# A change to a kernel

A Trainium2 kernel in raw Bass. Each change is traced through the code before it is run; then its result is given, and at the end why.

## The inputs

From the reference program:

~~~python
kernel_name = 'mk_decoder_postln_d2_seqx_r4_6eb10c'
~~~

The reference program's inputs, by name, type and shape:

~~~text
x: float32 [8, 256, 256]
ctx_1024: float32 [8, 256, 256]
fside_BxSxS2_0: float32 [8, 256, 256]
mask_BxS2_bf1: bool [8, 256]
mask_BxSxS2_ik1: int32 [8, 256, 256]
L0_attn_W: float32 [768, 256]
L0_attn_b: float32 [768]
L0_xattn_Wq: float32 [256, 256]
L0_xattn_Wk: float32 [256, 256]
L0_xattn_Wv: float32 [256, 256]
L0_xattn_Wo: float32 [256, 256]
L0_xattn_bo: float32 [256]
L0_xattn_g1: float32 [256]
L0_xattn_b1: float32 [256]
L0_xattn_g2: float32 [256]
L0_xattn_b2: float32 [256]
L0_ffn_n1_w: float32 [256]
L0_ffn_n2_w: float32 [256]
L0_ffn_wq: float32 [256, 256]
L0_ffn_wk: float32 [256, 256]
L0_ffn_wv: float32 [256, 256]
L0_ffn_wo: float32 [256, 256]
L0_ffn_qn_w: float32 [16]
L0_ffn_kn_w: float32 [16]
L0_ffn_gate_w: float32 [4, 256]
L0_ffn_e0_up: float32 [512, 256]
L0_ffn_e0_down: float32 [256, 512]
L0_ffn_e1_w1: float32 [512, 256]
L0_ffn_e1_w2: float32 [512, 256]
L0_ffn_e1_down: float32 [256, 512]
L0_ffn_e2_l1: float32 [512, 256]
L0_ffn_e2_l2: float32 [512, 512]
L0_ffn_e2_l3: float32 [512, 512]
L0_ffn_e2_l4: float32 [256, 512]
L0_ffn_e3_down: float32 [256, 256]
L0_ffn_e3_up: float32 [512, 256]
L0_ffn_e3_out: float32 [256, 512]
L1_attn_ln_w: float32 [256]
L1_attn_ln_b: float32 [256]
L1_attn_Wq: float32 [256, 256]
L1_attn_bq: float32 [256]
L1_attn_Wk: float32 [256, 256]
L1_attn_bk: float32 [256]
L1_attn_Wv: float32 [256, 256]
L1_attn_bv: float32 [256]
L1_attn_Wo: float32 [256, 256]
L1_attn_bo: float32 [256]
L1_xattn_wq_k: float32 [256, 256]
L1_xattn_wq_b: float32 [256]
L1_xattn_wk_k: float32 [256, 256]
L1_xattn_wk_b: float32 [256]
L1_xattn_wv_k: float32 [256, 256]
L1_xattn_wv_b: float32 [256]
L1_xattn_wo_k: float32 [256, 256]
L1_xattn_wo_b: float32 [256]
L1_ffn_wg: float32 [256, 8]
L1_ffn_w1: float32 [8, 256, 1024]
L1_ffn_b1: float32 [8, 1024]
L1_ffn_w2: float32 [8, 1024, 256]
L1_ffn_b2: float32 [8, 256]
~~~

## The kernel

This version passes the check below. Parts that the changes do not touch are left out, as marked.

~~~python
from contextlib import ExitStack
import numpy as np
import concourse.bass as bass
from concourse import mybir
F32 = mybir.dt.float32
BF16 = mybir.dt.bfloat16
I32 = mybir.dt.int32
U32 = mybir.dt.uint32
U8 = mybir.dt.uint8
ALU = mybir.AluOpType
ACT = mybir.ActivationFunctionType
AX = mybir.AxisListType
P = 128
B, S, C = 8, 256, 256
H, D = 16, 16
CC = C // P
# ... lines 17 to 20 left out
HID = 512
# ... lines 22 to 27 left out
SHIFT = 3
# ... lines 29 to 31 left out
class Signal:
    def __init__(self, name, sem, known, step=1):
        self.name, self.sem, self.known, self.step, self.count = name, sem, known, step, 0
    def __call__(self, *label):
        self.count += self.step
        assert self.known["pass"] or not label or (self.name, label) not in self.known, label
        self.known[self.name, label] = self.count
        return self.sem, self.step
    def at(self, *label):
        assert not self.known["pass"] or (self.name, label) in self.known, (self.name, label)
        return self.sem, self.known.get((self.name, label), self.step)
def build(nc, t, known):
    outer = ExitStack()
    with outer:
        x5_dram = nc.dram_tensor("x5_rows", [B * S, C], F32, kind="Internal").ap()
        slots_dram = nc.dram_tensor("slot_rows", [E1 * CAP, C], F32, kind="Internal").ap()
        expert_dram = nc.dram_tensor("expert_rows", [E1 * CAP, C], F32, kind="Internal").ap()
        with ExitStack() as ctx:
            attention_layers(nc, ctx, t, known, x5_dram)
        with ExitStack() as ctx:
# ... lines 52 to 114 stand in the diff
    order += attend(1, 4, between(0, 4))
    for _, steps in sorted(between(1, 4).items()):
        order += steps
    return order
def attention_layers(nc, ctx, t, known, x5_dram):
    def sb(name, shape, dt=F32):
        return ctx.enter_context(nc.sbuf_tensor(name, shape, dt))
    work = []
    def signal(name, step=1):
        sem = ctx.enter_context(nc.semaphore(name))
        work.append(sem)
        return Signal(name, sem, known, step)
    ident = sb("ident", [P, P])
    ident_b = sb("ident_b", [P, P], BF16)
    causal_q = sb("causal_q", [P, P], BF16)
    causal_k = sb("causal_k", [P, P], BF16)
    rope_swap = sb("rope_swap", [P, P])
    head_ones = sb("head_ones", [P, P])
    rope_cos = sb("rope_cos", [P, S])
# ... lines 134 to 145 left out
    l2 = sb("l2", [P, 4, HID])
    l3 = sb("l3", [P, 4, HID])
# ... lines 148 to 150 left out
    gate = sb("gate", [P, CC, 4])
# ... lines 152 to 155 left out
    T = [sb(f"t{s}", [P, TT, C]) for s in range(STREAMS)]
    QK = [sb(f"qk{s}", [P, 2, CC, S]) for s in range(STREAMS)]
    SP = [sb(f"split{s}", [P, 6, CC * S], BF16) for s in range(STREAMS)]
    QKS = [sb(f"stack{s}", [ROWS + SHIFT, H // 2, 2, 2, S], BF16) for s in range(STREAMS)]
    V = [sb(f"v{s}", [P, TT, H, 32]) for s in range(STREAMS)]
    GP = [sb(f"gp{s}", [P, TT, S]) for s in range(STREAMS)]
    NQ = [sb(f"nq{s}", [P, TT, S], BF16) for s in range(STREAMS)]
    NK = [sb(f"nk{s}", [P, TT, S], BF16) for s in range(STREAMS)]
    PR = sb("probs", [P, 5, 2, TT, S])
    HIDDEN = [PR[:, k, :, :, :].rearrange("p a b c -> p (a b) c") for k in range(5)]
    m_u8 = [sb(f"m_u8{s}", [P, TT], U8) for s in range(STREAMS)]
    mr_u8 = [sb(f"mr_u8{s}", [1, S], U8) for s in range(STREAMS)]
    m_col = [sb(f"m_col{s}", [P, TT]) for s in range(STREAMS)]
    m_row = [sb(f"m_row{s}", [1, S], BF16) for s in range(STREAMS)]
    ST = [sb(f"st{s}", [P, TT, 6]) for s in range(STREAMS)]
    MV = [sb(f"mv{s}", [P, TT, 2]) for s in range(STREAMS)]
    VE = [sb(f"ve{s}", [P, 2, TT]) for s in range(STREAMS)]
    RSTD = [sb(f"rstd{s}", [P, 2, TT]) for s in range(STREAMS)]
    MX = [sb(f"mx{s}", [P, H, TT]) for s in range(STREAMS)]
    MB = [sb(f"max_parts{s}", [P, TT, 2, SHIFT, H // 2], BF16) for s in range(STREAMS)]
    MT = [sb(f"mT{s}", [SHIFT * H, S], BF16) for s in range(STREAMS)]
    RS = [sb(f"rs{s}", [P, TT, H]) for s in range(STREAMS)]
    GT = [sb(f"gt{s}", [P, 10, TT, 4]) for s in range(STREAMS)]
# ... lines 179 to 185 stand in the diff
    act_read = signal("act_read")
    dve_read = signal("dve_read")
    exped = signal("exped")
    maxed = signal("maxed")
    dve_step = signal("dve_step")
    act_step = signal("act_step")
    pool_step = signal("pool_step")
    dve_chain = signal("dve_chain")
    pool_chain = signal("pool_chain")
    x_in = [signal(f"x_in{s}", 16) for s in range(STREAMS)]
    mask_in = [signal(f"mask_in{s}", 16) for s in range(STREAMS)]
    ctx_in = [signal(f"ctx_in{s}", 16) for s in range(STREAMS)]
    group_in = [signal(f"group_in{s}", 16) for s in range(STREAMS)]
    stack_in = [signal(f"stack_in{s}", 16) for s in range(STREAMS)]
    shift_in = [signal(f"shift_in{s}", 16) for s in range(STREAMS)]
    x_out = signal("x_out", 16)
    consts_in = ctx.enter_context(nc.semaphore("consts_in"))
    weights_in = [ctx.enter_context(nc.semaphore(f"weights_in{l}")) for l in range(LAYERS + 1)]
# ... lines 204 to 223 left out
    CONSTS = [(ident, "ident"), (rope_swap, "rope_swap"), (head_ones, "head_ones"), (rope_cos, "rope_cos"),
              (rope_sin, "rope_sin"), (cols, "cols"), (rows, "rows"), (gate, "gate"), (prefer, "prefer")]
    EXPERTS = [(up0, "up0"), (l1, "l1"), (l2, "l2"), (downs, "downs"), (down3, "down3"), (l3, "l3"), (up3, "up3"),
               (up1a, "up1a"), (up1b, "up1b")]
    with nc.Block() as block:
        @block.sync
        def _(sp):
# ... lines 231 to 244 left out
        def _(pool):
# ... lines 246 to 250 left out
        def _(dve):
# ... lines 252 to 268 left out
    def bank_of(*label):
        return BANK[known.get(("bank", label), 0)]
    def slot_of(*label):
        return SLOT[known.get(("slot", label), 0)]
    def mixing(s, l, p):
        return mixed.at(s, l, p) if p % 2 == 0 else bank_filled.at("o", s, l, p // 2)
    READER = {"T": act_read, "TC": act_read, "q": act_read, "k": act_read, "neg": act_read, "o": act_read,
              "y": dve_read, "yT": act_read, "w": dve_read, "gate": dve_read, "e0": act_read, "e1a": act_read,
              "e1b": dve_read, "e2a": act_read, "e2b": act_read, "e2c": act_read, "e3a": act_read, "e3b": act_read,
              "down": dve_read}
    def reader(label):
        kind, s, l = label[:3]
        if kind in ("q2", "k2"):
            return act_read if l == 2 else dve_read
        if kind == "v":
            return dve_read if l in VROW else act_read
        return READER[kind]
    @block.tensor
    def _(pe):
# ... lines 288 to 297 stand in the diff
            known["bank", label] = at
            return BANK[at]
        def slot(phase, *label):
            k = turns["slot"] % 2
            turns["slot"] += 1
            if last_in_slot[k] is not None:
                was, lab = last_in_slot[k]
                pe.wait_ge(*(maxed if was == "max" else exped).at(*lab))
            last_in_slot[k] = (phase, label)
            known["slot", (phase, *label)] = k
            return SLOT[k]
        def transposes(label, src):
            ps = bank(*label)
            for c in range(CC):
                for tt in range(TT):
                    mm = pe.transpose(ps[:, c, tt * P:(tt + 1) * P], src[:, tt, c * P:(c + 1) * P], ident[:, :])
            mm.then_inc(*bank_filled(*label))
        def turn(s, l):
# ... lines 316 to 324 left out
        def source(s, l):
            if l == 1:
                pe.wait_ge(*act_read.at("TC", s, 0))
# ... lines 328 to 332 left out
        def project(kind, s, l, w, src):
            ps = bank(kind, s, l)
            for co in range(CC):
                for ci in range(CC):
                    mm = pe.matmul(ps[:, co, :], proj[:, w, ci, co * P:(co + 1) * P], src[:, ci, :],
                                   start=ci == 0, stop=ci == CC - 1)
            mm.then_inc(*bank_filled(kind, s, l))
        def project_rows(kind, s, l, w, src):
            ps = bank(kind, s, l)
            for tt in range(TT):
                for ci in range(CC):
                    mm = pe.matmul(ps[:, tt, :], src[:, ci, tt * P:(tt + 1) * P], proj[:, w, ci, :],
                                   start=ci == 0, stop=ci == CC - 1)
            mm.then_inc(*bank_filled(kind, s, l))
        def project_again(s, l):
            for n, kind in enumerate(("q", "k")):
                if l == 2:
                    pe.wait_ge(*act_step.at("sq" + kind, s))
                else:
                    pe.wait_ge(*act_read.at(kind, s, l))
                ps = bank(kind + "2", s, l)
# ... lines 354 to 357 left out
                mm.then_inc(*bank_filled(kind + "2", s, l))
# ... lines 359 to 379 left out
        def turn_maxima(s, l):
            ps = bank("neg", s, l)
            out = ps[:, 0, :].bitcast(BF16)
            pe.wait_ge(*dve_step.at("parts", s, l))
# ... lines 384 to 386 left out
            mm.then_inc(*bank_filled("neg", s, l))
        def scores_for_exp(s, l, p):
            ps = slot("exp", s, l, p)
            if p == 0:
                pe.wait_ge(*shift_in[s].at(l, 1))
            for a in range(2):
                h = 2 * p + a
                for kt in range(TT):
                    q0 = kt * P if l in CAUSAL else 0
                    masked = l in CAUSAL or l == 4
                    mm = pe.matmul(ps[:, a, kt, q0:S], keys(s, h)[:, kt * P:(kt + 1) * P],
                                   queries(s, h)[:, q0:S], start=True, stop=not masked)
                    if l in CAUSAL:
                        mm = pe.matmul(ps[:, a, kt, kt * P:(kt + 1) * P], ident_b[:, :], causal_k[:, :],
                                       start=False, stop=True)
                    elif l == 4:
                        mm = pe.matmul(ps[:, a, kt, :], ident_b[:, :], NK[s][:, kt, :], start=False, stop=True)
            mm.then_inc(*slot_filled("exp", s, l, p))
        def mix_values(s, l, p):
# ... lines 406 to 412 stand in the diff
                pe.wait_ge(*pool_step.at("weighted", s, p))
            k = p % 3
# ... lines 415 to 421 stand in the diff
                    for kt in range(TT):
                        mm = pe.matmul(out, V[s][:, kt, h, :], PR[:, 3 + p % 2, a, kt, :], start=False,
                                       stop=kt == TT - 1)
                else:
                    for kt in range(TT):
                        q0 = kt * P if l in CAUSAL else 0
                        mm = pe.matmul(out[:, q0:S], V[s][:, kt, h, :], PR[:, k, a, kt, q0:S],
                                       start=kt == 0, stop=kt == TT - 1)
            if p % 2 == 0:
                mm.then_inc(*mixed(s, l, p))
            else:
                mm.then_inc(*bank_filled("o", s, l, p // 2))
        def turn_outputs(s, l, qt):
            if qt == 0:
                pe.wait_ge(*act_read.at("o", s, l, PAIRS // 2 - 1))
            O = QK[s][:, :, :, :].rearrange("p a b c -> p (a b) c")
            ps = bank("y", s, l, qt)
            for g in range(4):
                mm = pe.transpose(ps[:, g // 2, (g % 2) * P:(g % 2 + 1) * P], O[:, g, qt * P:(qt + 1) * P],
                                  ident[:, :])
            mm.then_inc(*bank_filled("y", s, l, qt))
        def expert(kind, s, w, src, kc, halves=2):
            for half in range(halves):
                ps = bank(kind, s, 2, half)
                for j in range(2):
                    o = (2 * half + j) * P
                    for k in range(kc):
                        mm = pe.matmul(ps[:, j, :], w[:, k, o:o + P], src[:, k, :], start=k == 0, stop=k == kc - 1)
                mm.then_inc(*bank_filled(kind, s, 2, half))
        def expert_down(s, e, src):
            ps = bank("down", s, 2, e)
            for tt in range(TT):
                for k in range(4):
                    mm = pe.matmul(ps[:, tt, 0:KEEP], src[:, k, tt * P:(tt + 1) * P], downs[:, e, k, :],
                                   start=k == 0, stop=k == 3)
            mm.then_inc(*bank_filled("down", s, 2, e))
        with pe.Fori(0, ROUNDS) as i:
            for step, s, l, n in SCHEDULE:
                if step == "T":
                    turn(s, l)
                elif step == "context":
                    turn_context(s)
                elif step == "q":
                    pe.wait_ge(weights_in[l], 16 * (1 + (l > 0)))
                    pe.wait_ge(*act_read.at("T", s, l))
# ... lines 467 to 471 left out
                elif step == "again" and l in (2, 3):
# ... lines 473 to 475 left out
                elif step == "shift":
                    turn_maxima(s, l)
                elif step == "exp":
# ... lines 479 to 483 left out
                elif step == "yT":
                    pe.wait_ge(*dve_read.at("y", s, l, TT - 1))
                    transposes(("yT", s, l), HB[s])
                elif step == "w" and l > 0:
                    pe.wait_ge(*act_read.at("yT", s, l))
                    project_rows("w", s, l, wo(l), HT[s])
                elif step == "gate":
                    pe.wait_ge(weights_in[LAYERS], 16 * len(EXPERTS))
                    pe.wait_ge(*act_read.at("T", s, "f"))
                    ps = bank("gate", s, 2)
                    for tt in range(TT):
                        for ci in range(CC):
                            mm = pe.matmul(ps[:, tt, 0:4], HT[s][:, ci, tt * P:(tt + 1) * P], gate[:, ci, :],
                                           start=ci == 0, stop=ci == CC - 1)
                    mm.then_inc(*bank_filled("gate", s, 2))
                elif step == "e0":
                    expert("e0", s, up0, HT[s], 2)
                elif step == "e2a":
# ... lines 502 to 511 stand in the diff
                    pe.wait_ge(*act_read.at("e3a", s, 2, 0))
                    expert("e3b", s, up3, HIDDEN[4], 2)
                elif step == "e1a":
                    expert("e1a", s, up1a, HT[s], 2)
# ... lines 516 to 523 stand in the diff
    @block.scalar
    def _(act):
        free = {k: None for k in range(5)}
        def take(k, reader_is_through):
            if free[k] is not None:
                act.wait_ge(*free[k])
            free[k] = reader_is_through
        def read_turned(kind, s, l, dst, names):
            act.wait_ge(*bank_filled.at(kind, s, l))
            ps = bank_of(kind, s, l)
            if names is None:
                act.activation(dst[:, :, :], ps[:, :, :], ACT.Copy).then_inc(*act_read(kind, s, l))
                return
            gain, bias = names
            for c in range(CC):
                a = act.activation(dst[:, c, :], ps[:, c, :], ACT.Identity, scale=col(gain, c),
                                   bias=col(bias, c) if bias else 0.0)
            a.then_inc(*act_read(kind, s, l))
        def read_projected(kind, s, l):
            n = "qk".index(kind)
            act.wait_ge(*bank_filled.at(kind, s, l))
            if l == 0:
                act.wait_ge(*pool_step.at("nk", s))
            ps = bank_of(kind, s, l)
            scale = 0.25 if kind == "q" and l != 2 else 1.0
            bias = (QB, KB)[n].get(l)
# ... lines 550 to 553 left out
            if bias is None:
# ... lines 555 to 564 left out
            a.then_inc(*act_read(kind, s, l))
        def exponentials(s, l, p):
            take(p % 3, mixing(s, l, p))
            act.wait_ge(*slot_filled.at("exp", s, l, p))
            ps = slot_of("exp", s, l, p)
# ... lines 570 to 578 left out
        def hidden(kind, s, k, func, through, halves=2):
            take(k, through)
            for half in range(halves):
                act.wait_ge(*bank_filled.at(kind, s, 2, half))
                act.activation(HIDDEN[k][:, 2 * half:2 * half + 2, :], bank_of(kind, s, 2, half)[:, :, :], func)\
                   .then_inc(*act_read(kind, s, 2, half))
        with act.Fori(0, ROUNDS) as i:
            for step, s, l, n in SCHEDULE:
                if step == "T":
                    read_turned("T", s, l, HT[s], GAIN.get(l))
                elif step == "context":
                    read_turned("TC", s, 0, GP[s], ("g2", "b2"))
                elif step in ("q", "k"):
                    read_projected(step, s, l)
                elif step == "v" and l not in VROW:
                    act.wait_ge(*bank_filled.at("v", s, l))
                    for tt in range(TT):
                        a = act.activation(V[s][:, tt, :, 0:D],
                                           bank_of("v", s, l)[:, tt, :].rearrange("p (h d) -> p h d", d=D), ACT.Copy)
                    a.then_inc(*act_read("v", s, l))
                elif step == "again" and l == 2:
                    for k, kind in enumerate(("q", "k")):
                        act.wait_ge(*bank_filled.at(kind + "2", s, l))
                        act.activation((HB, T)[k][s][:, :, :], bank_of(kind + "2", s, l)[:, :, :], ACT.Sqrt,
                                       bias=eps_col[:, :], scale=1.0 / D).then_inc(*act_read(kind + "2", s, l))
                elif step == "shift":
                    act.wait_ge(*bank_filled.at("neg", s, l))
                    src = bank_of("neg", s, l)[:, 0, :].bitcast(BF16)[0:SHIFT * H, 0:S]
                    act.activation(MT[s][:, :], src, ACT.Copy).then_inc(*act_read("neg", s, l))
                elif step == "exp":
                    exponentials(s, l, n)
# ... lines 610 to 635 stand in the diff
        def then(ins):
            ins.then_inc(*dve_chain())
            dve.wait_ge(dve_chain.sem, dve_chain.count)
        def later(ins):
            ins.then_inc(*dve_chain())
            return dve_chain.count
        def read(count):
            dve.wait_ge(dve_chain.sem, count)
        def statistics(s, src, label, mean_square):
            for tt in range(TT):
                a = dve.bn_stats(ST[s][:, tt, :], src[:, tt, :])
            then(a)
            for tt in range(TT):
                a = dve.bn_aggr(MV[s][:, tt, :], ST[s][:, tt, :])
            if mean_square:
                then(a)
                then(dve.tensor_tensor(VE[s][:, 0, :], MV[s][:, :, 0], MV[s][:, :, 0], ALU.mult))
                a = dve.tensor_tensor(MV[s][:, :, 1], VE[s][:, 0, :], MV[s][:, :, 1], ALU.add)
            a.then_inc(*dve_step("stat", *label))
        def centred(s, src, dst, which):
            for tt in range(TT):
                a = dve.tensor_scalar(dst[:, tt, :], src[:, tt, :], MV[s][:, tt, 0:1], RSTD[s][:, which, tt:tt + 1],
                                      ALU.subtract, ALU.mult)
            return a
        def normalise(s, l, after):
            dve.wait_ge(*pool_step.at("rstd", s, l))
            if after in SELF_LN:
                centred(s, T[s], HB[s], 1).then_inc(*dve_step("h", s, after))
                centred(s, T[s], X[s], 0).then_inc(*dve_step("x", s, after))
            else:
                centred(s, T[s], X[s], 0).then_inc(*dve_step("h", s, after))
        def read_values(s, l):
            dve.wait_ge(*bank_filled.at("v", s, l))
            ps = bank_of("v", s, l)
            dve.wait_ge(*pool_step.at("v_zeros" if l == 4 else "v_ones", s))
            for tt in range(TT):
                a = dve.tensor_tensor(V[s][:, tt, :, 0:D], ps[:, tt, :].rearrange("p (h d) -> p h d", d=D),
                                      rows[:, VROW[l], :].rearrange("p (h d) -> p h d", d=D), ALU.add)
            a.then_inc(*dve_read("v", s, l))
        def rotate(s, l):
            for n, kind in enumerate(("q", "k")):
                dve.wait_ge(*bank_filled.at(kind + "2", s, l))
                sin = rope_sin[:, :].unsqueeze(1).to_broadcast([P, CC, S])
                dve.tensor_tensor((HB, T)[n][s][:, :, :], bank_of(kind + "2", s, l)[:, :, :], sin, ALU.mult)\
                   .then_inc(*dve_read(kind + "2", s, l))
            done = []
            for n, kind in enumerate(("q", "k")):
                dve.wait_ge(*dve_read.at(kind + "2", s, l))
                dve.wait_ge(*pool_step.at("cos" + kind, s, l))
                done.append(later(dve.tensor_tensor(QK[s][:, n, :, :], QK[s][:, n, :, :], (HB, T)[n][s][:, :, :],
                                                    ALU.add)))
            return done
        def normalise_heads(s, l):
            inverse, done = [], []
            for n, kind in enumerate(("q", "k")):
                dve.wait_ge(*act_read.at(kind + "2", s, l))
                root = (HB, T)[n][s][:, :, :]
                inverse.append(later(dve.reciprocal(root, root)))
            for n in range(2):
                read(inverse[n])
                done.append(later(dve.tensor_tensor(QK[s][:, n, :, :], QK[s][:, n, :, :], (HB, T)[n][s][:, :, :],
                                                    ALU.mult)))
            return done
        def split(s, l, done):
            full = [QK[s][:, n, :, :].rearrange("p a b -> p (a b)") for n in range(2)]
            part = [[SP[s][:, 3 * n + j, :] for j in range(3)] for n in range(2)]
            if done is None:
                for kind in "qk":
                    dve.wait_ge(*act_read.at(kind, s, l))
# ... lines 705 to 709 left out
            for n in range(2):
                if done is not None:
# ... lines 712 to 720 left out
            a.then_inc(*dve_step("split", s, l))
# ... lines 722 to 730 left out
        def maxima_parts(s, l):
# ... lines 732 to 737 left out
            dve.tensor_scalar(MB[s][:, :, :, 2, :], m, -1.0, None, ALU.mult).then_inc(*dve_step("parts", s, l))
        def outputs(s, l, qt):
            dve.wait_ge(*bank_filled.at("y", s, l, qt))
            ps = bank_of("y", s, l, qt)[:, :, :].rearrange("p a (b e) -> p (a b) e", e=32)
            then(dve.reciprocal(RS[s][:, qt, :].unsqueeze(2), ps[:, :, D:D + 1]))
            dst = HB[s][:, qt, :].rearrange("p (h d) -> p h d", d=D)
            dve.tensor_tensor(dst, ps[:, :, 0:D], RS[s][:, qt, :].unsqueeze(2).to_broadcast([P, H, D]), ALU.mult)\
               .then_inc(*dve_read("y", s, l, qt))
        def residual(s, l):
            t_, x_ = T[s][:, :, :], X[s][:, :, :]
            if l == 0:
                dve.wait_ge(*dve_read.at("y", s, l, TT - 1))
                then(dve.tensor_tensor(t_, x_, HB[s][:, :, :], ALU.add))
                return
            dve.wait_ge(*bank_filled.at("w", s, l))
            ps = bank_of("w", s, l)
            if l == 2:
                dve.tensor_copy(T[s][:, :, 0:SKIP], X[s][:, :, 0:SKIP])
                dve.tensor_tensor(T[s][:, :, SKIP:C], ps[:, :, SKIP:C], X[s][:, :, SKIP:C], ALU.add)\
                   .then_inc(*dve_read("w", s, l))
            else:
                dve.wait_ge(*pool_step.at("xb", s, l))
                dve.tensor_tensor(t_, ps[:, :, :], x_, ALU.add).then_inc(*dve_read("w", s, l))
            dve.wait_ge(*dve_read.at("w", s, l))
        def routing(s):
# ... lines 763 to 765 left out
            dve.wait_ge(*dve_read.at("gate", s, 2))
# ... lines 767 to 787 left out
        def read_gate(s):
            dve.wait_ge(*bank_filled.at("gate", s, 2))
            dve.tensor_scalar(GT[s][:, 2, :, :], bank_of("gate", s, 2)[:, :, 0:4], 3.4028235e38, -3.4028235e38,
                              ALU.min, ALU.max).then_inc(*dve_read("gate", s, 2))
            dve.wait_ge(*dve_read.at("gate", s, 2))
            then(dve.tensor_reduce(GM[s][:, 0, :], GT[s][:, 2, :, :], AX.X, ALU.max))
            dve.tensor_tensor(GT[s][:, 0, :, :], GT[s][:, 2, :, :],
                              GM[s][:, 0, :].unsqueeze(2).to_broadcast([P, TT, 4]), ALU.subtract)\
               .then_inc(*dve_step("gate_sub", s))
        def add_expert(s, e):
            dve.wait_ge(*bank_filled.at("down", s, 2, e))
            ps = bank_of("down", s, 2, e)
            for tt in range(TT):
                acc = T[s][:, tt, SKIP:C]
                a = dve.scalar_tensor_tensor(out=acc, in0=ps[:, tt, 0:KEEP], scalar=GT[s][:, 9, tt, e:e + 1], in1=acc,
                                             op0=ALU.mult, op1=ALU.add)
            a.then_inc(*dve_read("down", s, 2, e))
            dve.wait_ge(*dve_read.at("down", s, 2, e))
        with dve.Fori(0, ROUNDS) as i:
            for step, s, l, n in SCHEDULE:
                if step == "context":
                    dve.wait_ge(*ctx_in[s].at(0))
                    statistics(s, HB[s], (s, "c"), False)
                    dve.wait_ge(*pool_step.at("rstd", s, "c"))
                    centred(s, HB[s], HB[s], 0).then_inc(*dve_step("hc", s))
                elif step == "v" and l in VROW:
                    read_values(s, l)
                elif step == "split":
                    split(s, l, normalise_heads(s, l) if l == 2 else rotate(s, l) if l == 3 else None)
                elif step == "max":
                    maximum(s, l, n)
                elif step == "parts":
                    maxima_parts(s, l)
                elif step == "exp" and l == 4:
                    dve.wait_ge(*exped.at(s, l, n))
                    dve.wait_ge(*group_in[s].at())
                    if n >= 2:
                        dve.wait_ge(*mixing(s, l, n - 2))
                    elif s == 1:
                        dve.wait_ge(*mixing(0, l, PAIRS - 2 + n))
                    dve.tensor_tensor(PR[:, 3 + n % 2, 0, :, :], PR[:, n % 3, 0, :, :], GP[s][:, :, :], ALU.mult)\
                       .then_inc(*dve_step("weighted", s, n))
                elif step == "y":
                    outputs(s, l, n)
                elif step == "w":
                    residual(s, l)
                elif step == "stat":
                    statistics(s, T[s], (s, l), l == 2)
                elif step == "norm" and l == 2:
                    dve.wait_ge(*pool_step.at("rstd", s, 2))
                    for tt in range(TT):
                        a = dve.tensor_scalar(HB[s][:, tt, :], T[s][:, tt, :], RSTD[s][:, 0, tt:tt + 1], None, ALU.mult)
                    a.then_inc(*dve_step("h", s, "f"))
                    dve.wait_ge(*dve_step.at("h", s, "f"))
                    then(dve.tensor_tensor(T[s][:, :, :], T[s][:, :, :], X[s][:, :, :], ALU.add))
                elif step == "norm":
                    normalise(s, l, 3 if l == "f" else l + 1)
                elif step == "gate":
                    read_gate(s)
                elif step == "route":
                    routing(s)
                elif step == "e1b":
# ... lines 850 to 856 stand in the diff
                    add_expert(s, n)
            finish(dve, i)
    @block.gpsimd
    def _(pool):
        def then(ins):
            ins.then_inc(*pool_chain())
            pool.wait_ge(pool_chain.sem, pool_chain.count)
        def inverse_roots(s, l, eps, again=None):
            pool.wait_ge(*dve_step.at("stat", s, l))
            a = pool.tensor_scalar(VE[s][:, 0, :], MV[s][:, :, 1], eps, None, ALU.add)
            n = 1
            if again is not None:
                a = pool.tensor_scalar(VE[s][:, 1, :], MV[s][:, :, 1], 1.0 + again, eps * again, ALU.mult, ALU.add)
                n = 2
            then(a)
            pool.tensor_tensor(RSTD[s][:, 0:n, :], VE[s][:, 0:n, :], neg_half[:, 0:n, :], ALU.pow)\
                .then_inc(*pool_step("rstd", s, l))
        with pool.Fori(0, ROUNDS) as i:
            for s in range(STREAMS):
                pool.memset(V[s][:, :, :, D:32], 1.0).then_inc(*pool_step("v_ones", s))
            for step, s, l, n in SCHEDULE:
                if step == "context":
                    inverse_roots(s, "c", eps_n)
                    pool.wait_ge(*mask_in[s].at("all"))
                    for dst, src in ((NQ[s], QK[s][:, 0, :, :]), (NK[s], QK[s][:, 1, :, :])):
                        a = pool.tensor_scalar(dst[:, :, :], src.bitcast(I32), 1.0e9, -1.0e9, ALU.mult, ALU.add)
# ... lines 883 to 887 left out
                elif step == "stat":
                    if l == 2:
                        inverse_roots(s, l, eps_f)
                    else:
                        inverse_roots(s, l, eps_n, {0: eps_n, 1: eps_f, "f": eps_n}.get(l))
# ... lines 893 to 895 left out
                elif step == "again" and l == 3:
                    for k, kind in enumerate(("q", "k")):
                        pool.wait_ge(*bank_filled.at(kind + "2", s, l))
# ... lines 899 to 901 left out
                elif step == "exp" and l == 4:
# ... lines 903 to 910 left out
                elif step == "split" and l in OROW:
                    pool.wait_ge(*dve_step.at("h" if l == 4 else "x", s, l))
                    pool.wait_ge(*bank_filled.at("T", s, l))
# ... lines 914 to 920 left out
    def _(sp):
        flat = "b p t c -> (b p) t c"
        def stack(s, l):
            sp.wait_ge(*dve_step.at("split", s, l))
# ... lines 925 to 927 left out
        with sp.Fori(0, ROUNDS) as i:
# ... lines 929 to 937 left out
            for step, s, l, n in SCHEDULE:
                at = bass.ds(2 * i + s, 1)
                if step == "split":
                    stack(s, l)
                elif step == "shift":
                    sp.wait_ge(*act_read.at("neg", s, l))
# ... lines 944 to 946 left out
                elif step == "T" and l == 2:
                    sp.wait_ge(*bank_filled.at("v", s, 1))
# ... lines 949 to 962 left out
def routed_mixture(nc, ctx, t, known, x5_dram, slots_dram, expert_dram):
    def sb(name, shape, dt=F32):
        return ctx.enter_context(nc.sbuf_tensor(name, shape, dt))
    def signal(name, step=1):
        return Signal(name, ctx.enter_context(nc.semaphore(name)), known, step)
    G = B * S // P
# ... lines 969 to 971 left out
    FC = DFF // P
# ... lines 973 to 993 left out
    hid = [sb(f"hid{k}", [P, FC, CAP]) for k in range(2)]
# ... lines 995 to 1000 left out
    half = sb("neg_half2", [P, G])
    BANK = [ctx.enter_context(nc.psum_tensor(f"pbank{i}", [P, 512], F32)) for i in range(8)]
# ... lines 1003 to 1028 left out
    UPS = [BANK[k] for k in range(2, 5)]
    DOWNS = [BANK[k] for k in range(5, 8)]
    @block.sync
    def _(sp):
# ... lines 1033 to 1059 left out
    def logits(pe, g):
        pe.wait_ge(*act_turned.at(g))
        for ci in range(CC):
            mm = pe.matmul(BANK[2][:, g * E1:(g + 1) * E1], xt[:, g % 2, ci, :], wg[:, ci, :],
# ... lines 1064 to 1066 left out
    def _(pe):
        pe.wait_ge(*const_in.at("b2"))
        for g in range(G):
# ... lines 1070 to 1072 left out
            for c in range(CC):
                mm = pe.transpose(BANK[g % 2][:, c * P:(c + 1) * P], x5[:, g, c * P:(c + 1) * P], ident[:, :])
# ... lines 1075 to 1080 left out
        pe.matmul(BANK[3][:, 0:P], upto_b[:, :], flat, start=True, stop=True)
        pe.matmul(BANK[4][:, 0:P], ones_b[:, :], flat, start=True, stop=True).then_inc(*pe_counts("all"))
        for n in range(ST // 2):
# ... lines 1084 to 1087 left out
            for c in range(CC):
                for k in range(2):
                    mm = pe.transpose(BANK[n % 2][:, (2 * c + k) * P:(2 * c + k + 1) * P],
# ... lines 1091 to 1093 left out
        for e in range(E1):
# ... lines 1095 to 1107 left out
            for j, (c0, m) in enumerate(CH):
                if e >= 1:
                    pe.wait_ge(*dve_down.at(e - 1, j))
                for f in range(FC):
                    mm = pe.matmul(DOWNS[j][0:m, 0:C], hid[e % 2][:, f, c0:c0 + m], w2[e % 2][:, f, :],
# ... lines 1113 to 1115 left out
    def _(act):
        for g in range(G):
# ... lines 1118 to 1120 left out
            act.activation(xt[:, g % 2, :, :].rearrange("p a b -> p (a b)"), BANK[g % 2][:, 0:2 * P], ACT.Copy)\
# ... lines 1122 to 1124 left out
        for n in range(ST // 2):
            act.wait_ge(*pe_rows.at(n))
            act.activation(xs[:, :, 2 * n * P:(2 * n + 2) * P], BANK[n % 2][:, :].rearrange("p (a b) -> p a b", a=CC),
                           ACT.Copy).then_inc(*act_rows(n))
        for e in range(E1):
            for f in range(FC):
# ... lines 1131 to 1133 left out
                act.activation(hid[e % 2][:, f, :], UPS[(e * FC + f) % 3][:, 0:CAP], ACT.Relu,
                               bias=b1[:, e, f:f + 1]).then_inc(*act_up(e, f))
    @block.vector
    def _(dve):
# ... lines 1138 to 1147 left out
        dve.memset(half[:, :], -0.5).then_inc(*dve_done("half"))
# ... lines 1149 to 1151 left out
        then(dve.tensor_copy(L(2), BANK[2][:, 0:P].rearrange("p (g e) -> p g e", e=E1)))
# ... lines 1153 to 1163 left out
        tv = BANK[4][:, 0:P].rearrange("p (g e) -> p g e", e=E1)
        then(dve.tensor_copy(tot[:, :, :], tv))
        src, k, n = tot[:, :, :], 1, 0
        while k < G:
            dst = run[:, n % 2, :, :]
            dve.tensor_copy(dst[:, 0:k, :], src[:, 0:k, :])
            then(dve.tensor_tensor(dst[:, k:G, :], src[:, k:G, :], src[:, 0:G - k, :], ALU.add))
            src, k, n = dst, 2 * k, n + 1
        then(dve.tensor_tensor(src, src, tot[:, :, :], ALU.subtract))
        then(dve.tensor_tensor(src, src, BANK[3][:, 0:P].rearrange("p (g e) -> p g e", e=E1), ALU.add))
        then(dve.tensor_tensor(src, src, L(4), ALU.mult))
        a = dve.tensor_reduce(R(3), src, AX.X, ALU.add)
# ... lines 1176 to 1205 left out
    def _(pool):
# ... lines 1207 to 1225 left out
        pool.tensor_tensor(rstd[:, :], ve[:, :], half[:, :], ALU.pow).then_inc(*pool_done("rstd"))
def layouts(inp):
    a = {k: np.asarray(v) for k, v in inp.items()}
    f = np.float32
    order = np.array([(hh * 2 + c) * D + d for c in range(CC) for d in range(D) for hh in range(H // CC)])
# ... lines 1231 to 1238 left out
    for q, k, v in qkv:
        ws += [q[:, order], k[:, order], v]
# ... lines 1241 to 1244 left out
    cs = [two(a["L0_xattn_g1"]), two(a["L0_xattn_b1"]), two(a["L0_xattn_g2"]), two(a["L0_xattn_b2"]),
          two(a["L0_ffn_n1_w"]), two(a["L0_ffn_n2_w"]), two(a["L1_attn_ln_w"]), two(a["L1_attn_ln_b"]),
          two(b0[:C][order]), two(b0[C:2 * C][order]), two(a["L1_attn_bq"][order]), two(a["L1_attn_bk"][order]),
          two(a["L1_xattn_wq_b"][order]), two(a["L1_xattn_wk_b"][order]),
# ... lines 1249 to 1253 left out
    for name, src in (("up0", "e0_up"), ("up1a", "e1_w1"), ("up1b", "e1_w2"), ("l1", "e2_l1"), ("l2", "e2_l2"),
                      ("l3", "e2_l3"), ("down3", "e3_down"), ("up3", "e3_up"), ("gate", "gate_w")):
        out[name] = chunked(a["L0_ffn_" + src].T)
# ... lines 1257 to 1286 left out
    return {k: np.ascontiguousarray(v) for k, v in out.items()}
def program(nc, arrays, known):
    t = {}
    for name, v in arrays.items():
# ... lines 1291 to 1296 left out
def kernel(**inputs):
    import concourse.bacc as bacc
    from concourse.bass_utils import run_bass_kernel_spmd
# ... lines 1300 to 1304 left out
    r = run_bass_kernel_spmd(nc, [{f"in_{k}": v for k, v in arrays.items()}], core_ids=[0])
    return r.results[0]["out_x"].reshape(B, S, C)
~~~

## The check

Each version is built for the chip and then run in the instruction-level simulator with its race detector on. The run must end, and the outputs must be finite and agree with the reference within bounds. A version can fail by a data race, a semaphore race, a deadlock, NaN or inf, wrong values, a read of memory that it has not written, or a refusal by the build. The simulator fills memory that was never written with NaN and refuses most reads of bytes that still belong to an earlier tile. The race detector takes semaphore waits and drains, with what follows from them, as order. Queue order serves between TensorE's matmuls and transposes, except in the row-tile case below; on another engine it does not order a compute instruction's write after an earlier compute instruction's read, whatever the distance. It also counts as data races, when nothing orders them, two engines on one PSUM bank and 32-partition quadrant, reads included; two matmuls from different row tiles of one tiling mode into one bank and quadrant; and two Pool instructions in which different Q7 cores both read or both write the same 16 partitions, the cores being counted from each operand's start partition. A wait on an engine's compute instruction covers its earlier compute instructions. Most reads of SBUF or PSUM bytes last written under another tensor's name are refused, padding included.

## Change 1, to the kernel above

~~~diff
--- before.py
+++ after.py
@@ -52,63 +52,77 @@
             routed_mixture(nc, ctx, t, known, x5_dram, slots_dram, expert_dram)
 def schedule():
     def between(s, l):
-        at = {0: [("y", s, l, 0)], 1: [("y", s, l, 1)], 4: [("stat", s, l, 0)], 6: [("norm", s, l, 0)]}
+        at = {0: [("y", s, l, 0)], 1: [("y", s, l, 1)], 4: [("stat", s, l, 0)], 5: [("norm", s, l, 0)]}
         if l > 0:
             at[2] = [("yT", s, l, 0)]
             at[3] = [("w", s, l, 0)]
         else:
             at[2] = [("w", s, l, 0)]
+            at[3] = [("k", s, 1, 0)]
+            at[4] += [("v", s, 1, 0)]
         if l == 2:
-            at[7] = [("T", s, "f", 0), ("gate", s, 2, 0)]
-            at[10] = [("route", s, 2, 0)]
+            at[6] = [("T", s, "f", 0), ("gate", s, 2, 0)]
+            at["parts"] = [("e0", s, 2, 0), ("route", s, 2, 0)]
+            at["shift"] = [("e3a", s, 2, 0)]
+            at["exp0"] = [("down", s, 2, 0)]
+        elif l == 0:
+            at[7] = [("T", s, 1, 0)]
+            at["parts"] = [("q", s, 1, 0)]
+            at["exp0"] = [("split", s, 1, 0)]
         elif l < LAYERS - 1:
             at[7] = [("T", s, l + 1, 0)]
-            at[8] = [("q", s, l + 1, 0), ("k", s, l + 1, 0)]
-            at[9] = [("v", s, l + 1, 0)]
-            at[10] = [("again", s, l + 1, 0)]
-            at[11] = [("split", s, l + 1, 0)]
+            at["parts"] = [("q", s, l + 1, 0)]
+            at["shift"] = [("k", s, l + 1, 0), ("v", s, l + 1, 0)]
+            at["exp0"] = [("again", s, l + 1, 0)]
+            at["exp1"] = [("split", s, l + 1, 0)]
         else:
             at[7] = [("out", s, l, 0)]
         return at
     def begin(s):
-        return {0: [("context", s, 0, 0), ("T", s, 0, 0)], 1: [("q", s, 0, 0), ("k", s, 0, 0)],
-                2: [("v", s, 0, 0), ("split", s, 0, 0)]}
+        return {0: [("context", s, 0, 0), ("T", s, 0, 0)], 1: [("q", s, 0, 0)],
+                "parts": [("k", s, 0, 0)], "shift": [("v", s, 0, 0), ("split", s, 0, 0)]}
     def after_experts(s):
-        return {0: [("stat", s, "f", 0)], 1: [("norm", s, "f", 0)], 2: [("T", s, 3, 0)],
-                3: [("q", s, 3, 0), ("k", s, 3, 0)], 4: [("v", s, 3, 0), ("again", s, 3, 0)], 5: [("split", s, 3, 0)]}
+        return {0: [("stat", s, "f", 0)], 1: [("norm", s, "f", 0)], 3: [("T", s, 3, 0)], 4: [("q", s, 3, 0)],
+                "parts": [("k", s, 3, 0)], "shift": [("v", s, 3, 0)], "exp0": [("again", s, 3, 0)],
+                "exp1": [("split", s, 3, 0)]}
     def attend(s, l, other):
         for p in range(PAIRS):
             yield ("max", s, l, p)
             yield from other.get(p, ())
         yield ("parts", s, l, 0)
-        yield from other.get(8, ())
+        yield from other.get("parts", ())
         yield ("shift", s, l, 0)
+        yield from other.get("shift", ())
         for p in range(PAIRS):
             yield ("exp", s, l, p)
             if p >= 2:
                 yield ("mix", s, l, p - 2)
-            yield from other.get(9 + p, ())
+            yield from other.get(f"exp{p}", ())
         yield ("mix", s, l, PAIRS - 2)
         yield ("mix", s, l, PAIRS - 1)
-        yield from other.get(17, ())
-    def experts(s, other):
-        names = [("e0", 0), ("e2a", 0), ("down", 0), ("e2b", 0), ("e3a", 0), ("e2c", 0), ("e3b", 0), ("e1a", 0),
-                 ("down", 2), ("e1b", 0), ("down", 3), ("down", 1)]
+    def experts(s, other, names):
+        places = PLACES[len(names)]
         for n, (name, e) in enumerate(names):
             yield (name, s, 2, e)
-            for k in PLACES[n]:
+            for k in places[n]:
                 yield from other.get(k, ())
-    PLACES = [[0, 1], [2], [3], [4], [5, 6], [7], [8], [9, 10], [11], [], [], []]
+    FIRST = [("e2a", 0), ("e3b", 0), ("e2b", 0), ("down", 3), ("e2c", 0), ("e1a", 0), ("down", 2), ("e1b", 0),
+             ("down", 1)]
+    SECOND = [("e0", 0), ("e2a", 0), ("e3a", 0), ("down", 0), ("e2b", 0), ("e3b", 0), ("e2c", 0), ("down", 3),
+              ("e1a", 0), ("down", 2), ("e1b", 0), ("down", 1)]
+    PLACES = {9: [[0, 1], [2], [3], [4, 5], [6, 7, "parts"], ["shift"], ["exp0"], ["exp1"], []],
+              12: [[0], [1], [], [3], [4], ["parts"], ["shift"], ["exp0"], [], ["exp1"], [], []]}
     order = []
-    for _, steps in sorted(begin(0).items()):
+    for steps in begin(0).values():
         order += steps
     order += attend(0, 0, begin(1))
     order += attend(1, 0, between(0, 0))
     for l in (1, 2):
         order += attend(0, l, between(1, l - 1))
         order += attend(1, l, between(0, l))
-    order += experts(0, between(1, 2))
-    order += experts(1, after_experts(0))
+    order += experts(0, {k: v for k, v in between(1, 2).items() if k not in ("parts", "shift", "exp0")}
+                     | {"parts": [("route", 1, 2, 0)]}, FIRST)
+    order += experts(1, after_experts(0), SECOND)
     order += attend(0, 3, after_experts(1))
     order += attend(1, 3, between(0, 3))
     order += attend(0, 4, between(1, 3))
@@ -179,7 +193,6 @@
     GM = [sb(f"gmx{s}", [P, 6, TT]) for s in range(STREAMS)]
     SLOT = [ctx.enter_context(nc.psum_tensor(f"slot{i}", [P, 2, TT, S], F32)) for i in range(2)]
     BANK = [ctx.enter_context(nc.psum_tensor(f"bank{i}", [P, 2, S], F32)) for i in range(4)]
-    MIX = 3
     bank_filled = signal("bank_filled")
     slot_filled = signal("slot_filled")
     mixed = signal("mixed")
@@ -288,10 +301,9 @@
         last_in_bank = [None] * 4
         last_in_slot = [None] * 2
         turns = {"bank": 0, "slot": 0}
-        def bank(*label, at=None):
-            if at is None:
-                at = turns["bank"] % 3
-                turns["bank"] += 1
+        def bank(*label):
+            at = turns["bank"] % 4
+            turns["bank"] += 1
             if last_in_bank[at] is not None:
                 pe.wait_ge(*reader(last_in_bank[at]).at(*last_in_bank[at]))
             last_in_bank[at] = label
@@ -406,7 +418,7 @@
             if p == 0:
                 pe.wait_ge(*reader(("v", s, l)).at("v", s, l))
             if p % 2 == 0:
-                bank("o", s, l, p // 2, at=MIX)
+                bank("o", s, l, p // 2)
             pe.wait_ge(*exped.at(s, l, p))
             if l == 4:
                 pe.wait_ge(*dve_step.at("weighted", s, p))
@@ -415,7 +427,7 @@
             for a in range(2):
                 h = 2 * p + a
                 row = 32 * (h % 4)
-                out = BANK[MIX][row:row + 32, 0, :]
+                out = bank_of("o", s, l, p // 2)[row:row + 32, 0, :]
                 if l == 4:
                     for kt in range(TT):
                         pe.matmul(out, sum_cols[:, :], PR[:, k, a, kt, :], start=kt == 0, stop=False)
@@ -502,10 +514,10 @@
                     expert("e2a", s, l1, HT[s], 2)
                 elif step == "e2b":
                     pe.wait_ge(*act_read.at("e2a", s, 2, 1))
-                    expert("e2b", s, l2, HIDDEN[1], 4)
+                    expert("e2b", s, l2, HIDDEN[0], 4)
                 elif step == "e2c":
                     pe.wait_ge(*act_read.at("e2b", s, 2, 1))
-                    expert("e2c", s, l3, HIDDEN[3], 4)
+                    expert("e2c", s, l3, HIDDEN[1], 4)
                 elif step == "e3a":
                     expert("e3a", s, down3, HT[s], 2, 1)
                 elif step == "e3b":
@@ -516,8 +528,8 @@
                 elif step == "e1b":
                     expert("e1b", s, up1b, HT[s], 2)
                 elif step == "down":
-                    src, made = {0: (0, act_read.at("e0", s, 2, 1)), 2: (0, act_read.at("e2c", s, 2, 1)),
-                                 3: (1, act_read.at("e3b", s, 2, 1)), 1: (2, dve_read.at("e1b", s, 2, 1))}[n]
+                    src, made = {0: (3, act_read.at("e0", s, 2, 1)), 2: (0, act_read.at("e2c", s, 2, 1)),
+                                 3: (2, act_read.at("e3b", s, 2, 1)), 1: (3, dve_read.at("e1b", s, 2, 1))}[n]
                     pe.wait_ge(*made)
                     expert_down(s, n, HIDDEN[src])
             finish(pe, i)
@@ -610,26 +622,26 @@
                 elif step == "mix" and n % 2 == 1:
                     act.wait_ge(*bank_filled.at("o", s, l, n // 2))
                     O = QK[s][:, :, :, :].rearrange("p a b c -> p (a b) c")
-                    act.activation(O[:, n // 2, :], BANK[MIX][:, 0, :], ACT.Copy).then_inc(*act_read("o", s, l, n // 2))
+                    act.activation(O[:, n // 2, :], bank_of("o", s, l, n // 2)[:, 0, :], ACT.Copy).then_inc(*act_read("o", s, l, n // 2))
                 elif step == "yT":
                     read_turned("yT", s, l, HT[s], None)
                 elif step == "route":
                     act.wait_ge(*dve_step.at("gate_sub", s))
                     act.activation(GT[s][:, 1, :, :], GT[s][:, 0, :, :], ACT.Exp).then_inc(*act_step("gate_exp", s))
                 elif step == "e0":
-                    hidden("e0", s, 0, ACT.Gelu, bank_filled.at("down", s, 2, 0))
+                    hidden("e0", s, 3, ACT.Gelu, bank_filled.at("down", s, 2, 0))
                 elif step == "e2a":
-                    hidden("e2a", s, 1, ACT.Gelu, bank_filled.at("e2b", s, 2, 1))
+                    hidden("e2a", s, 0, ACT.Gelu, bank_filled.at("e2b", s, 2, 1))
                 elif step == "e2b":
-                    hidden("e2b", s, 3, ACT.Gelu, bank_filled.at("e2c", s, 2, 1))
+                    hidden("e2b", s, 1, ACT.Gelu, bank_filled.at("e2c", s, 2, 1))
                 elif step == "e2c":
                     hidden("e2c", s, 0, ACT.Gelu, bank_filled.at("down", s, 2, 2))
                 elif step == "e3a":
                     hidden("e3a", s, 4, ACT.Gelu, bank_filled.at("e3b", s, 2, 1), 1)
                 elif step == "e3b":
-                    hidden("e3b", s, 1, ACT.Gelu, bank_filled.at("down", s, 2, 3))
+                    hidden("e3b", s, 2, ACT.Gelu, bank_filled.at("down", s, 2, 3))
                 elif step == "e1a":
-                    hidden("e1a", s, 2, ACT.Silu, bank_filled.at("down", s, 2, 1))
+                    hidden("e1a", s, 3, ACT.Silu, bank_filled.at("down", s, 2, 1))
             finish(act, i)
     @block.vector
     def _(dve):
@@ -850,7 +862,7 @@
                     for half in range(2):
                         dve.wait_ge(*bank_filled.at("e1b", s, 2, half))
                         dve.wait_ge(*act_read.at("e1a", s, 2, half))
-                        hid = HIDDEN[2][:, 2 * half:2 * half + 2, :]
+                        hid = HIDDEN[3][:, 2 * half:2 * half + 2, :]
                         dve.tensor_tensor(hid, bank_of("e1b", s, 2, half)[:, :, :], hid, ALU.mult)\
                            .then_inc(*dve_read("e1b", s, 2, half))
                 elif step == "down":
~~~

### Trace

1. Hunks in order.
- `between`: norm moves from 6 to 5. For l==0, `k` and `v` of layer 1 move to places 3 and 4, T stays at 7, q goes to "parts", split to "exp0". For l==2, e0, e3a and down 0 enter attention. String keys appear.
- `begin`, `after_experts`, `attend`, `experts`: new places and the FIRST/SECOND/PLACES lists.
- MIX is removed; `bank` rotates over 4 banks and "o" joins the rotation.
- `mix_values` and the ACT copy use `bank_of("o", ...)`.
- HIDDEN indices: e0→3, e2a→0, e2b→1, e2c→0, e3a→4, e3b→2, e1a/e1b→3, with matching `down` sources.

2. Are any steps lost or any sort illegal? `sorted(between(1, 4).items())` sees keys 0, 1, 2, 3, 4, 5, 7 only, all integers. `begin(0).values()` gives context, T, q, k, v, split. FIRST has 9 names and places 0,1 / 2 / 3 / 4,5 / 6,7,parts / shift / exp0 / exp1. After filtering, `between(1, 2)` holds 0 to 6 plus route at "parts", all consumed. SECOND consumes 0, 1, 3, 4, parts, shift, exp0, exp1, which is all of `after_experts`. `attend` consumes 0..7, parts, shift and exp0..exp7. No step is lost.

3. Can the rotating "o" bank deadlock? It is opened at even p and released by ACT only after odd p. Between mix 0 and mix 1 come `other.get("exp2")` and `("exp", s, l, 3)`. No table has a key above exp1, and exp uses slots. Mix 6 and mix 7 are adjacent. So no bank is taken inside the open group, and the reader wait always names an earlier finished step. `known["bank", label]` is set before `bank_of` in the same PE trace, under the label `("o", s, l, p // 2)` in both places.

4. Does the "o" group keep its accumulation? Heads 4j..4j+3 write rows 0, 32, 64, 96, one quadrant each. By the Trainium skill's PSUM page, a start clears the bank only over the written quadrants, so the second pair does not disturb the first. ACT waits `bank_filled.at("o", ...)`, and the next writer of the bank waits `act_read` for that label.

5. HIDDEN against probabilities. In attend(1,2) the exps use slots 0, 1, 2, while e0 uses 3 and e3a uses 4. Down 0 reads 3 at exp0. FIRST: e2a takes 0 after mixing(1,2,6); e3b writes 2 after mixing(1,2,5) and reads 4; e2b writes 1 after mixing(1,2,7) and reads 0; down 3 reads 2; e2c rewrites 0 after `bank_filled` e2b; e1a takes 3 after down 0; down 2 reads 0; e1b works in place on 3; down 1 reads 3. Each `take` names a reader already earlier in the order. SECOND: e0(3), e2a(0), e3a(4), down 0, e2b(1), e3b(2), e2c(0), down 3, e1a(3), down 2, e1b, down 1. It closes likewise.

6. Does layer 4 overwrite HIDDEN[3] while it is read? For s=0, n=0 DVE has no mixing wait, but `add_expert(1, 1)` already waited `bank_filled.at("down", s, 2, e)`, which covers the PE read. The Pool half is in left-out lines; an `exped` wait there would cover it transitively.

7. Routing: for s=0, route sits at "parts" after gate at 6. ACT runs e0 and then gate_exp; PE's shift waits for the earlier `dve_step.at("parts", ...)`. No cycle. Down 0 at exp0 reads GT[9] after routing on the same DVE stream, and T[0] was completed by norm at 5.

8. The early k, data side. In attend(1,0,between(0,0)) the order is y0, y1, w, ("k",0,1), stat, ("v",0,1), norm, T, q. ACT writes `QK[s]` half 1, where layer 0's O chunks 2 and 3 lay. Their readers are the y transposes, earlier on PE; ACT's wait on `bank_filled.at("k", ...)` covers them, since matmuls complete in order. The source is context: `if l == 1: pe.wait_ge(*act_read.at("TC", s, 0))`. V is rewritten after the layer 0 mixes, covered by the "v" fill wait. These buffers are safe.

9. The early k, weight side. `project("k", ...)` reads `proj[:, w, ci, ...]`, loaded by DMA. The printed wait for layer l is `pe.wait_ge(weights_in[l], 16 * (1 + (l > 0)))`, and it stands in the branch `elif step == "q"`. Before the change q preceded k and v in every layer, so that one wait served all three. Now ("k",0,1) is the first layer 1 instruction of the whole program, and ("q",0,1) comes only at "parts", after T at place 7.
What has PE waited for by then? weights_in[0] reaching 16, from layer 0's q. weights_in[1] needs 32 and nothing printed has waited on it. The DMA page states that only the full count says a DMA's data has landed, and that completion is not FIFO per issuing engine. So the wait on weights_in[0] does not order layer 1's load.

10. Could a left-out line close this? Lines 467 to 471 are five: they fit the q projection plus two branches of two lines each for k and v, which leaves no room for a wait. Five lines of or after `source` are left out as well and could hold one, but the printed part waits only for "TC". The loads themselves are not printed either. The diff adds no weight wait.

11. Other moved steps: at l=2, "again" writes T and HB after the shift step, where PE has waited on DVE's parts, which lies behind the norm. In `begin`, k at "parts" comes after q of layer 0, so its weight wait stands. For layers 2, 3 and 4, q still precedes k and v.

12. Weighing. Bank rotation, hidden buffers and schedule tables close. The one open place is PE's read of layer 1 projection weights for k and v before the only printed wait on weights_in[1]. That would be an unordered DMA write against a PE read in the first round, met on every schedule by the race detector. The forecast is a data race, with doubt because the k branch and the rest of `source` are not printed.

Verdict before the run: it fails with a data race (chance of passing: 36 in 100).

### Result

The version deadlocked.

~~~text
DeadlockException: Deadlock detected!
simulate(): machine quiescent with 54 timeline(s) still parked — deadlock:
  core 0 I-1800: parked on SemWait { wait: SyncWait { sync_type: semaphore, id: 104, ant_name: Some("dve_read"), wait_mode: sem_ge_imm, wait_value: Some(31), wait_reg: None }, receive_overhead_ns: 29 }
  core 0 I-3196: parked on SemWait { wait: SyncWait { sync_type: semaphore, id: 100, ant_name: Some("bank_filled"), wait_mode: sem_ge_imm, wait_value: Some(129), wait_reg: None }, receive_overhead_ns: 8 }
[cut]
~~~

## Trying a fix

Counting DVE reads in schedule order, with layers 0 and 3 likely in `VROW`, 31 is stream 0's layer 3 `q2`. On PE, `("again", 0, 3, 0)` opens q2 and k2, then `e1a` opens two banks. `down` 2 opens the fourth bank after q2, so `turns["bank"] % 4` makes PE wait for q2's reader. DVE reads q2 only in `rotate`, at `split`, which `PLACES[12]` puts after `down` 2; DVE therefore first waits in `add_expert` for that unfilled bank. The cycle closes. The `bank_filled` 129 wait is the next stream 1 `T`; DVE's own wait, for 125, lies where the message is cut. The list with "exp1" after `down` set this off. The split must precede `down` 2. Elsewhere no bank is opened between layer 3's again and split.

~~~diff
--- before.py
+++ after.py
@@ -112,5 +112,5 @@
               ("e1a", 0), ("down", 2), ("e1b", 0), ("down", 1)]
     PLACES = {9: [[0, 1], [2], [3], [4, 5], [6, 7, "parts"], ["shift"], ["exp0"], ["exp1"], []],
-              12: [[0], [1], [], [3], [4], ["parts"], ["shift"], ["exp0"], [], ["exp1"], [], []]}
+              12: [[0], [1], [], [3], [4], ["parts"], ["shift"], ["exp0"], ["exp1"], [], [], []]}
     order = []
     for steps in begin(0).values():
~~~

DVE now runs `rotate` before `add_expert(1, 2)`, so q2 and k2 are read before PE needs their banks for `down` 2 and `e1b`. The two `e1a` banks wait only for readers of `v` and `down` 3, both earlier. The number of steps and fills stays the same. The remaining risk is that left-out waits of the split are not visible. Chance of passing: 70 in 100.

The patched version passed the check.

The pass confirms the cure for the four-bank cycle: `split` now runs on DVE before `down` 2, with no wait added and the rotation kept. It moves the split one expert step earlier, nothing else. With the split left after `down` 2, moving `again` behind `down` 2 as well should also serve (untried), so "The split must precede `down` 2" holds only while `again` stays where it is and DVE reads q2 only at `split`. The membership of `VROW` stays a guess at a left-out line. The patched version was not run on a chip. No race on layer 1's early weights showed.

## Why change 1 failed

The deciding rule comes from the code: a bank's reader must not stand, on its engine, behind a wait for that bank's next filler. Before the change, only e3a's single bank was taken between layer 3's "again" and "split" in the second stream's experts, so three rotating banks sufficed. A chip would hang too (not run); the Trainium skill's page on debugging hangs names unsatisfiable semaphore waits as a cause.

The trace in hindsight. Step 3 went wrong: "the reader wait always names an earlier finished step". It tested only the "o" group for banks taken in between, and assumed that every other reader runs at the step that fills the bank. Step 2 had `PLACES` in hand but checked only that no step was lost. Step 11 looked at "again" for l=2, where ACT reads at "again" itself, and passed over l=3, whose reader `rotate` is called at "split". Step 12's "Bank rotation, hidden buffers and schedule tables close" repeats the error.

The race forecast in steps 9 and 12 was not borne out: the patched version keeps k before q, adds no weight wait, and passes. Step 10's claim that lines 467 to 471 leave "no room for a wait" rested on a guess at left-out lines; where the order of the weights comes from is not shown.

To carry over. When a schedule moves steps around a rotating set of banks, list the banks taken between each fill and the step where its reader runs. If the rotation returns to that bank first, check whether the reader's engine must first wait for the new filler or anything behind it.
